# A change to a kernel

A Trainium2 kernel in raw Bass. Each change is traced through the code before it is run; then its result is given, and at the end why.

## The inputs

From the reference program:

~~~python
kernel_name = 'mk_vit_tower_cls_d1_tok_img1024_r4_2dd9b1'
~~~

The reference program's inputs, by name, type and shape:

~~~text
x: float32 [16, 3, 256, 256]
cls_tok: float32 [1, 1, 256]
L0_tok_scharr: float32 [2, 1, 3, 3]
L0_attn_W_qkv: float32 [256, 768]
L0_attn_W_out: float32 [256, 256]
L0_ffn_ln1_w: float32 [256]
L0_ffn_ln2_w: float32 [256]
L0_ffn_wqkv: float32 [384, 256]
L0_ffn_wo: float32 [256, 256]
L0_ffn_gate_w: float32 [8, 256]
L0_ffn_w13: float32 [8, 1024, 256]
L0_ffn_w2: float32 [8, 256, 512]
~~~

## The kernel

This version passes the check below. Parts that the changes do not touch are left out, as marked.

~~~python
from contextlib import ExitStack
import numpy as np
import concourse.bass as bass
from concourse import mybir
P = 128
ALU = mybir.AluOpType
ACT = mybir.ActivationFunctionType
AX = mybir.AxisListType
F32 = mybir.dt.float32
F32R = mybir.dt.float32r
BF16 = mybir.dt.bfloat16
I32 = mybir.dt.int32
U32 = mybir.dt.uint32
B, C3, HW = 16, 3, 256
D = 256
NT = HW // P
KT = D // P
NH, HD = 16, 16
NKV = 4
NE, FFN = 8, 512
FT = FFN // P
GRAY = (0.2989, 0.587, 0.114)
EPS = 1e-5
PAIRS = NH // 2
QC = P + 2
SC = QC + 2 * P + 2
KC = 2 * P + 2
TC = 3 * P
TOKENS = B * HW + 1
REGION = -(-(TOKENS + 2 * P) // P) * P
SLOTS = 2 * TOKENS
MT = -(-(SLOTS + NE * (P - 1)) // P)
MT += MT % 2
DUMP = NE * REGION
ITERS = B // 2
KV_HEADS = (NH, NKV)
K_TILES = (2, 1)
OWN_STEPS = 27
RT = B * NT + 1
def constants():
    k = np.arange(P)[:, None]
    m = np.arange(P)[None, :]
    shifts = np.stack([(k == m + dy - 1) for dy in range(3)], 1).astype(np.float32)
    ident = np.eye(P, dtype=np.float32)
    neg = np.float32(-1e30)
    q0, q1 = k, k + P
    s0, s1 = m, m + P
    cls = np.ones((P, 2), bool)
    def grow(ok):
        return np.where(ok, np.float32(0), neg)
    win = [lambda q, s: (s <= q) & (q - s < 128), lambda q, s: s <= q]
    ms, mt = [], []
    for a in range(2):
        see = win[a]
        c0 = cls & ((q0 + 1 < 128) if a == 0 else True)
        c1 = cls & (a == 1)
        ms.append(grow(np.concatenate([c0, see(q0, s0), c1, see(q1, s0), see(q1, s1)], 1)))
# ... lines 58 to 69 left out
    small[:, 42] = np.arange(P) == 0
    small[:, 43:45] = np.where(np.arange(P)[:, None] == 0, 0, DUMP + np.arange(P)[:, None] + P * np.arange(2))
    small[:, 45:53] = np.arange(8) * REGION
    small[:, 53:55] = -0.5
    small[:, 64:64 + MT] = np.arange(MT)
    return {"c_shift": shifts, "c_ident": ident, "c_masks": mask_s, "c_maskt": mask_t,
            "c_rope": rope, "c_prefix": prefix, "c_small": small}
def vit_tower(nc, x, cls_tok, scharr, wqkv1, wout1, ln1, ln2, wqkv2, wo2, gate, w13, w2,
              c_shift, c_ident, c_masks, c_maskt, c_rope, c_prefix, c_small, out):
    hs = nc.dram_tensor("hs", [DUMP + 2 * P, D], F32, kind="Internal").ap()
    ys = nc.dram_tensor("ys", [MT * P, D], F32, kind="Internal").ap()
    rs = nc.dram_tensor("rs", [B, P, NT * D], F32, kind="Internal").ap()
    qd = [nc.dram_tensor(f"qd{s}", [2, 2, P, 2 * P], F32, kind="Internal").ap() for s in range(2)]
    kd = [nc.dram_tensor(f"kd{s}", [2, 2, P, 2 * P], F32, kind="Internal").ap() for s in range(2)]
    md = [nc.dram_tensor(f"md{s}", [2 * NH, 2 * P], F32, kind="Internal").ap() for s in range(2)]
    sems = {}
    root = ExitStack()
    def sem(name):
        if name not in sems:
            sems[name] = root.enter_context(nc.semaphore(name))
        return sems[name]
    def sb(ctx, name, shape, dt=F32):
        return ctx.enter_context(nc.sbuf_tensor(name, shape, dt))
    with root:
        small = sb(root, "small", [P, 256])
        ident = sb(root, "ident", [P, P])
        idle = sb(root, "idle", [P, 4])
        route = sb(root, "route", [P, RT, 6])
        counts = sb(root, "counts", [P, NE])
        cls_res = sb(root, "cls_res", [P, D])
        bank = [root.enter_context(nc.psum_tensor(f"bank{n}", [P, 512], F32)) for n in range(8)]
        A = ExitStack()
# ... lines 102 to 170 left out
        M = ExitStack()
        w13s = sb(M, "w13s", [P, KT, NE, 2 * FFN])
        w2s = sb(M, "w2s", [P, FT, NE, D])
        lnm = sb(M, "lnm", [P, KT])
        nt = sb(M, "nt", [P, NE])
        gt = sb(M, "gt", [P, NE, 33])
        start = sb(M, "start", [P, NE])
        over = sb(M, "over", [P, NE, MT])
        tile_e = sb(M, "tile_e", [P, MT])
        tile_s = sb(M, "tile_s", [P, MT])
        tile_l = sb(M, "tile_l", [P, MT])
        cap = sb(M, "cap", [P, MT])
        tile_i = sb(M, "tile_i", [P, 2, MT], I32)
        zrow = sb(M, "zrow", [P, D])
        zposf = sb(M, "zposf", [P, 2, NE])
# ... lines 186 to 188 left out
        ypos = sb(M, "ypos", [P, RT, 2], I32)
        xt = [sb(M, f"xt{n}", [P, D]) for n in range(2)]
        xT = [sb(M, f"xT{n}", [P, KT, P]) for n in range(2)]
        sg = [sb(M, f"sg{n}", [P, FFN]) for n in range(2)]
        gu = [sb(M, f"gu{n}", [P, FFN]) for n in range(2)]
        guT = [sb(M, f"guT{n}", [P, FT, P]) for n in range(2)]
        yo = [sb(M, f"yo{n}", [P, D]) for n in range(2)]
        fr = [sb(M, f"fr{n}", [P, NT, D]) for n in range(2)]
        fy = [sb(M, f"fy{n}", [P, NT, 2, D]) for n in range(2)]
        fw = [sb(M, f"fw{n}", [P, NT, 2]) for n in range(2)]
        fidx = [sb(M, f"fidx{n}", [P, NT, 2], I32) for n in range(2)]
        fo = [sb(M, f"fo{n}", [P, NT, D]) for n in range(2)]
        M.close()
        block = root.enter_context(nc.Block())
        G_STAGES = ["conv0", "conv1", "tr_y1", "q1", "k1", "v1", "mt1", "tr_o1", "out1",
                    "tr_y2", "qkv2a", "qkv2b", "tr_q2", "tr_k2", "mt2", "tr_o2", "out2",
                    "tr_x", "lgt", "rank"]
        G_USES = [(s, g) for s in range(2) for g in G_STAGES]
        assert len(G_USES) % 2 == 0
        def gbank(s, g):
            return bank[6 + G_USES.index((s, g)) % 2]
        def wait_apart(eng, which, value, col):
            eng.wait_ge(which, value)
            if eng is pool_engine[0]:
                return eng.tensor_tensor(idle[:, col:col + 1], small[:, 0:1], small[:, 0:1], ALU.add)
            else:
                return eng.memset(idle[:, col:col + 1], 0.0)
        pool_engine = []
        def written(i, s, g):
            return sem("g_written"), i * len(G_USES) + G_USES.index((s, g)) + 1
        def read_sem(s, g):
            return sem(f"bank{6 + G_USES.index((s, g)) % 2}_read")
        def read(i, s, g):
            return read_sem(s, g), i * (len(G_USES) // 2) + G_USES.index((s, g)) // 2 + 1
        def g_free(pe, i, s, g):
            pe.wait_ge(read_sem(s, g), i * (len(G_USES) // 2) + G_USES.index((s, g)) // 2)
        CLS = ["load", "shift_ok", "bn", "aggr", "var", "pow", "ln", "tr", "trc", "qkv", "kh", "kl", "vcopy",
               "kdma", "tro", "troc", "out", "res",
               "bn2", "aggr2", "var2", "pow2", "va2", "vb2", "pow2b", "y2", "hn2", "tr2", "tr2c", "qkv2", "qkv2c",
               "trk", "kh2", "kl2", "vcopy2", "kdma2", "tro2", "troc2", "out2", "x2", "res2",
               "bn3", "aggr3", "sq3", "var3", "pow3", "xn3", "tr3", "tr3c", "lgt", "lgtc",
               "max", "midx", "midf", "dif", "exp", "den", "w0", "w1", "oh0", "oh1", "cnt", "rank0", "pose", "posm",
               "posd", "posi", "scat"]
        def after(eng, name):
            eng.wait_ge(sem("cls"), CLS.index(name) + 1)
        def cstep(ins, name, check=[0]):
            ins.then_inc(sem("cls"), 1)
        Z = slots[0]
        @block.sync
        def _(sp):
            n_const = 0
            for dst, src in ((small[:], c_small), (ident[:], c_ident), (shift[:], c_shift), (rope[:], c_rope),
                             (w_qkv1[:], wqkv1), (w_out1[:], wout1), (w_qkv2[:], wqkv2), (w_out2[:], wo2),
                             (w_gate[:], gate), (lnw[:, 0], ln1), (lnw[:, 1], ln2),
# ... lines 243 to 258 left out
            for h in range(NH):
                for part, row in ((0, 0), (1, 16), (0, 32), (1, 48)):
                    src = Z.khl[(h % 8) * 16:(h % 8) * 16 + 16, part, h // 8, 0:2].bitcast(F32)
                    sp.dma_start(kst[0][row:row + 16, h, 0:2].bitcast(F32), src).then_inc(sem("kcls1"), 16)
            after(sp, "kl2")
            for h in range(NKV):
                for part, row in ((0, 0), (1, 16), (0, 32), (1, 48)):
                    src = Z.khl[h * 16:h * 16 + 16, part, 0, 0:2].bitcast(F32)
                    sp.dma_start(kst[1][row:row + 16, h, 0:2].bitcast(F32), src).then_inc(sem("kcls2"), 16)
            def load(i, s):
                z = slots[s]
                sp.wait_ge(sem("gray"), i * 2)
                for t in range(NT):
                    src = x[bass.ds(i * 2 + s, 1), :, t * P:(t + 1) * P, :].rearrange("o c p w -> p (o c) w")
                    sp.dma_start(z.xin[:, t], src).then_inc(sem(f"xin{s}"), 16)
            def halo(i, s):
                z = slots[s]
                sp.wait_ge(sem("gray"), i * 2 + s + 1)
                for dx in range(3):
                    sp.dma_start(z.halo[dx:dx + 1, 1], z.gray[P - 1:P, 0, dx:dx + HW]).then_inc(sem(f"halo{s}"), 16)
                    sp.dma_start(z.halo[3 + dx:4 + dx, 0], z.gray[0:1, 1, dx:dx + HW]).then_inc(sem(f"halo{s}"), 16)
            def stack(i, s, a):
# ... lines 281 to 288 left out
                sp.wait_ge(sem(f"qd{s}"), 16 * (2 * i + a + 1))
                for part, row in ((0, 0), (0, 16), (1, 32), (1, 48)):
                    sp.dma_start(qst[row:row + 16].bitcast(F32),
                                 qd[s][part].rearrange("m (h d) q -> d (m h) q", d=HD)).then_inc(sem(f"qst{a}{s}"), 16)
                sp.wait_ge(sem(f"kd{s}"), 16 * (2 * i + a + 1))
                for part, row in ((0, 0), (1, 16), (0, 32), (1, 48)):
                    src = kd[s][part].rearrange("m (h d) q -> d (m h) q", d=HD)[:, 0:KV_HEADS[a]]
                    sp.dma_start(kst[a][row:row + 16, :, 2:KC].bitcast(F32), src).then_inc(sem(f"kst{a}{s}"), 16)
            def maxrows(i, s, a):
                z = slots[s]
                sp.wait_ge(*read(i, s, f"mt{a + 1}"))
                sp.dma_start(md[s], z.mT[:]).then_inc(sem(f"md{s}"), 16)
                sp.wait_ge(sem(f"md{s}"), 16 * (2 * i + a + 1))
                sp.dma_start(qst[64:66].bitcast(F32), md[s].rearrange("(a h) q -> a h q", a=2))\
                    .then_inc(sem(f"mrow{a}{s}"), 16)
            def residual(i, s):
                z = slots[s]
                sp.wait_ge(sem("res"), i * 2 + s + 1)
                sp.dma_start(rs[bass.ds(i * 2 + s, 1)].rearrange("o p d -> p (o d)"),
                             z.res[:].rearrange("p t d -> p (t d)")).then_inc(sem(f"res_saved{s}"), 16)
            with sp.Fori(0, ITERS) as i:
                for s in range(2):
                    load(i, s)
                    halo(i, s)
                    for a in range(2):
                        stack(i, s, a)
                        maxrows(i, s, a)
                    residual(i, s)
            for s in range(2):
                sp.wait_ge(sem(f"scat{s}"), 64 * ITERS)
                sp.wait_ge(sem(f"res_saved{s}"), 16 * ITERS)
                sp.wait_ge(sem("routed"), B)
            sp.dma_start(lnm[:], ln2).then_inc(sem("lnm"), 16)
            for k in range(KT):
                sp.dma_start(w13s[:, k], w13[:, k]).then_inc(sem("w13"), 16)
            sp.dma_start(w2s[:], w2).then_inc(sem("w2"), 16)
            sp.wait_ge(sem("tile_i"), 1)
            sp.wait_ge(sem("zero"), 16 * 2 * NE)
            with sp.Fori(0, MT // 2) as j:
                for n in range(2):
                    sp.wait_ge(sem(f"tr_e{n}"), j)
                    row = sp.value_load(tile_i[0:1, 1, bass.ds(j * 2 + n, 1)], min_val=0, max_val=DUMP - P)
                    sp.dma_start(xt[n][:], hs[bass.ds(row, P), :]).then_inc(sem(f"xt{n}"), 16)
                for n in range(2):
                    sp.wait_ge(sem(f"yo{n}"), j + 1)
                    sp.dma_start(ys[bass.ds((j * 2 + n) * P, P), :], yo[n][:]).then_inc(sem(f"ys{n}"), 16)
            for n in range(2):
                sp.wait_ge(sem(f"ys{n}"), 16 * (MT // 2))
            sp.dma_start(zrow[0:1, 0:1], small[0:1, 0:1]).then_inc(sem("ys_all"), 16)
            with sp.Fori(0, ITERS) as i:
                for s in range(2):
                    sp.wait_ge(sem(f"fo{s}"), i)
                    sp.dma_start(fr[s][:].rearrange("p t d -> p (t d)"),
                                 rs[bass.ds(i * 2 + s, 1)].rearrange("o p d -> p (o d)")).then_inc(sem(f"fr{s}"), 16)
                for s in range(2):
                    sp.wait_ge(sem(f"fo{s}"), i + 1)
                    for t in range(NT):
                        dst = out[bass.ds(i * 2 + s, 1), 1 + t * P:1 + (t + 1) * P, :].rearrange("o p d -> p (o d)")
                        sp.dma_start(dst, fo[s][:, t]).then_inc(sem(f"stored{s}"), 16)
            sp.wait_ge(sem("cls_out"), 1)
            sp.dma_start(out[:, 0, :], fo[0][0:B, 0]).then_inc(sem("stored0"), 16)
            sp.wait_ge(sem("stored0"), 32 * ITERS + 16)
            sp.wait_ge(sem("stored1"), 32 * ITERS)
        @block.gpsimd
        def _(pool):
# ... lines 354 to 366 left out
            def rsqrt(ins, outs, ready, done):
                pool.wait_ge(*ready)
                pool.tensor_tensor(outs, ins, small[:, 53:54].broadcast_to([P, ins.shape[1]]), ALU.pow).then_inc(*done)
# ... lines 370 to 375 left out
            for k in range(2):
                pool.indirect_dma_start(out=hs, out_offset=bass.IndirectOffsetOnAxis(ap=Z.pos[:, 0, k:k + 1], axis=0),
                                        in_=Z.xn[:, 0], in_offset=None).then_inc(sem("cls_scat"), 16)
            def rope_half(i, s):
# ... lines 380 to 391 left out
            def class_value(i, s, a):
                z = slots[s]
                pool.wait_ge(sem(f"pcls{a}"), i * 2 + s + 1)
                for t in range(NT):
                    pool.tensor_tensor(z.ocls[:, t], vc[a][:], z.pcls[:, t].unsqueeze(2).broadcast_to([P, NH, HD + 1]),
                                       ALU.mult).then_inc(sem(f"ocls{a}"), 1)
            def scatter(i, s):
                z = slots[s]
                wait_apart(pool, sem("pos"), i * 2 + s + 1, 1)
                for t in range(NT):
                    for k in range(2):
                        pool.indirect_dma_start(
                            out=hs, out_offset=bass.IndirectOffsetOnAxis(ap=z.pos[:, t, k:k + 1], axis=0),
                            in_=z.xn[:, t], in_offset=None).then_inc(sem(f"scat{s}"), 16)
# ... lines 406 to 422 left out
            def gather(s, t, k, done):
                pool.indirect_dma_start(out=fy[s][:, t, k], out_offset=None, in_=ys,
                                        in_offset=bass.IndirectOffsetOnAxis(ap=fidx[s][:, t, k:k + 1], axis=0))\
                    .then_inc(done, 16)
# ... lines 427 to 437 left out
        def _(act):
            act.wait_ge(sem("const"), 16 * 14)
            def ccopy(dst, src, name, before):
                after(act, before)
                act.activation(dst, src, ACT.Copy).then_inc(sem("cls"), 1)
            fb = bank[6]
            for (name, before) in (("trc", "tr"), ("troc", "tro"), ("tr2c", "tr2"), ("qkv2c", "qkv2"),
                                   ("troc2", "tro2"), ("tr3c", "tr3")):
                if name == "qkv2c":
                    ccopy(Z.qkv[:, 0], fb[:, 0:384], name, before)
                else:
                    ccopy(Z.yT[:, :, 0:P], fb[:, 0:2 * P], name, before)
            after(act, "dif")
            act.activation(Z.ew[:, 0, 0:1], Z.ew[:, 0, 0:1], ACT.Exp).then_inc(sem("cls"), 1)
            def edges(i, s):
                z = slots[s]
                act.wait_ge(*written(i, s, "conv0"))
                act.activation(z.h0[:], gbank(s, "conv0")[:], ACT.Abs, scale=0.5).then_inc(read_sem(s, "conv0"), 1)
                act.wait_ge(*written(i, s, "conv1"))
                act.activation(z.tmp[:], gbank(s, "conv1")[:], ACT.Abs, scale=0.5).then_inc(read_sem(s, "conv1"), 1)
            def take(i, s, g, dst, src, scale=1.0):
                act.wait_ge(*written(i, s, g))
                act.activation(dst, src, ACT.Copy, scale=scale).then_inc(read_sem(s, g), 1)
            def high(i, s, a, g, key, dst, src, scale):
                act.wait_ge(*written(i, s, g))
                act.activation(dst, src, ACT.Copy, scale=scale).then_inc(sem(f"{key}hi{a}"), 1)
            def attention(i, s, a):
                z = slots[s]
# ... lines 466 to 468 left out
                for p in range(PAIRS):
# ... lines 470 to 472 left out
                    for u in range(2):
                        src = bank[2 * (p % 2) + u][:, 0:TC]
                        ins = act.activation(prob[p % 2][:, u], src, ACT.Exp)
                    ins.then_inc(sem(f"exp{a}"), 1)
            with act.Fori(0, ITERS) as i:
                for s in range(2):
                    z = slots[s]
# ... lines 480 to 483 left out
                    high(i, s, 0, "k1", "k", z.khl[:, 0], full("k1"), 1.0)
                    act.wait_ge(*written(i, s, "v1"))
                    for t in range(NT):
                        ins = act.activation(z.v[0][:, t, :, 0:HD],
                                             full("v1")[:, t].rearrange("p (h d) -> p h d", h=NH), ACT.Copy)
                    ins.then_inc(read_sem(s, "v1"), 1)
                    attention(i, s, 0)
                    take(i, s, "tr_o1", z.yT[:], full("tr_o1"))
                    take(i, s, "tr_y2", z.yT[:], full("tr_y2"))
                    for t, g in enumerate(("qkv2a", "qkv2b")):
                        take(i, s, g, z.qkv[:, t].rearrange("p h d -> p (h d)"), gbank(s, g)[:, 0:384])
                    high(i, s, 1, "tr_q2", "q", z.qhl[:, 0], full("tr_q2"), 0.25)
                    high(i, s, 1, "tr_k2", "k", z.khl[0:64, 0, 0], gbank(s, "tr_k2")[0:64, 0:256], 1.0)
                    attention(i, s, 1)
                    take(i, s, "tr_o2", z.yT[:], full("tr_o2"))
                    take(i, s, "tr_x", z.yT[:], full("tr_x"))
                    act.wait_ge(sem("dtop"), i * 2 + s + 1)
                    act.activation(z.ew[:, :, 0], z.ew[:, :, 0], ACT.Exp).then_inc(sem("etop"), 1)
            with act.Fori(0, MT // 2) as j:
                for n in range(2):
                    act.wait_ge(sem(f"tr_e{n}"), j + 1)
                    act.wait_ge(sem(f"up{n}"), j)
                    act.activation(xT[n][:], bank[0][:, 0:2 * P], ACT.Copy).then_inc(sem(f"xT{n}"), 1)
                    act.wait_ge(sem(f"up{n}"), j + 1)
                    act.activation(sg[n][:], bank[2 + 2 * n][:], ACT.Silu).then_inc(sem(f"silu{n}"), 1)
                    act.wait_ge(sem(f"tr_g{n}"), j + 1)
                    act.activation(guT[n][:], bank[6][:], ACT.Copy).then_inc(sem(f"guT{n}"), 1)
        @block.tensor
        def _(pe):
            pe.wait_ge(sem("const"), 16 * 14)
            def transpose_blocks(dst, src, cols):
                return pe.transpose(dst, src, ident[:])
            def cmm(name, before, groups):
                after(pe, before)
                for dst, pairs in groups:
                    for n, (lt, rh) in enumerate(pairs):
                        ins = pe.matmul(dst, lt, rh, start=(n == 0), stop=(n == len(pairs) - 1))
                ins.then_inc(sem("cls"), 1)
            def ctr(name, before, src, cols=(P, P)):
                after(pe, before)
                for n, c in enumerate(cols):
                    ins = pe.transpose(fb[0:c, n * P:(n + 1) * P], src[:, n * P:n * P + c], ident[:])
                ins.then_inc(sem("cls"), 1)
            fb, fc, fd = bank[6], bank[7], bank[4]
            fk = [(Z.yT[:, k, 0:P]) for k in range(KT)]
            ctr("tr", "ln", Z.y[:, 0])
# ... lines 530 to 538 left out
            after(pe, "qkv2c")
            pe.transpose(fd[0:64, 0:P], Z.qkv[:, 0, 16:20, :].rearrange("p h d -> p (h d)"), ident[:])\
                .then_inc(sem("cls"), 1)
            ctr("tro2", "kdma2", Z.tmp[:, 0])
# ... lines 543 to 552 left out
            def conv(i, s):
                z = slots[s]
                for f in range(2):
# ... lines 556 to 558 left out
                    for dx in range(3):
                        pe.matmul(gbank(s, f"conv{f}")[:], band[:, f, dx], z.gray[:, :, dx:dx + HW],
                                  start=(dx == 0), stop=False)
                    if f == 0:
                        pe.wait_ge(sem(f"halo{s}"), 16 * 6 * (i + 1))
                    pe.matmul(gbank(s, f"conv{f}")[:], edgew[:, f], z.halo[:], start=False, stop=True)\
                        .then_inc(sem("g_written"), 1)
            def tr(i, s, g, src, ready):
                g_free(pe, i, s, g)
                pe.wait_ge(sem(ready), i * 2 + s + 1)
                for k in range(KT):
                    for t in range(NT):
                        c = k * 2 * P + t * P
                        ins = pe.transpose(gbank(s, g)[:, c:c + P], src[:, t, k * P:(k + 1) * P], ident[:])
                ins.then_inc(sem("g_written"), 1)
            def project_T(i, s, g, w, c0):
                g_free(pe, i, s, g)
                for m in range(2):
                    for k in range(KT):
                        ins = pe.matmul(gbank(s, g)[:, m * 2 * P:(m + 1) * 2 * P],
                                        w[:, k, c0 + m * P:c0 + (m + 1) * P], slots[s].yT[:, k],
                                        start=(k == 0), stop=(k == KT - 1))
                ins.then_inc(sem("g_written"), 1)
            def project(i, s, g, w, c0):
                g_free(pe, i, s, g)
                for t in range(NT):
                    for k in range(KT):
                        ins = pe.matmul(gbank(s, g)[:, t * D:(t + 1) * D], slots[s].yT[:, k, t * P:(t + 1) * P],
                                        w[:, k, c0:c0 + D], start=(k == 0), stop=(k == KT - 1))
                ins.then_inc(sem("g_written"), 1)
            def attention(i, s, a):
# ... lines 590 to 613 left out
                def values(p):
                    pe.wait_ge(sem(f"exp{a}"), (i * 2 + s) * PAIRS + p + 1)
                    for u in range(2):
                        h = 2 * p + u
                        w = prob[p % 2][:, u]
                        c = slice(h * (HD + 1), (h + 1) * (HD + 1))
                        pe.matmul(bank[4][:, c], w[:, 0:P], z.v[a][:, 0, h // rep], start=True, stop=True)
                        pe.matmul(bank[5][:, c], w[:, P:2 * P], z.v[a][:, 0, h // rep], start=True, stop=False)
                        ins = pe.matmul(bank[5][:, c], w[:, 2 * P:TC], z.v[a][:, 1, h // rep], start=False, stop=True)
                    ins.then_inc(sem(f"pv{a}"), 1)
# ... lines 624 to 629 left out
                for p in range(PAIRS):
# ... lines 631 to 634 left out
                    for u in range(2):
                        h = 2 * p + u
                        o = bank[2 * (p % 2) + u]
                        pe.matmul(o[:, 0:TC], identb[:], mask_t[:, a], start=True, stop=False)
                        pe.matmul(o[:, 0:2 * P], kst[a][0:66, h // rep, 2:P + 2], qst[0:66, h], start=False, stop=False)
                        ins = pe.matmul(o[:, 2 * P:TC], kst[a][0:66, h // rep, P + 2:KC], qst[0:66, h, P:2 * P],
                                        start=False, stop=True)
                    ins.then_inc(sem(f"st{a}"), 1)
                    if p >= 1:
                        values(p - 1)
                values(PAIRS - 1)
            with pe.Fori(0, ITERS) as i:
                for s in range(2):
                    z = slots[s]
# ... lines 649 to 670 left out
                    for m in range(2):
                        for t in range(NT):
                            ins = pe.transpose(gbank(s, "tr_q2")[:, m * 2 * P + t * P:m * 2 * P + (t + 1) * P],
                                               rot[:, t, m * P:(m + 1) * P], ident[:])
                    ins.then_inc(sem("g_written"), 1)
                    pe.wait_ge(sem("const"), 16 * 14)
                    g_free(pe, i, s, "tr_k2")
                    for t in range(NT):
                        ins = pe.transpose(gbank(s, "tr_k2")[0:64, t * P:(t + 1) * P], rot[:, t, D:D + 64], ident[:])
                    ins.then_inc(sem("g_written"), 1)
                    attention(i, s, 1)
# ... lines 682 to 685 left out
                    pe.wait_ge(*read(i, s, "tr_x"))
                    g_free(pe, i, s, "lgt")
                    for t in range(NT):
                        for k in range(KT):
                            ins = pe.matmul(gbank(s, "lgt")[:, t * NE:(t + 1) * NE], z.yT[:, k, t * P:(t + 1) * P],
                                            w_gate[:, k], start=(k == 0), stop=(k == KT - 1))
                    ins.then_inc(sem("g_written"), 1)
                    g_free(pe, i, s, "rank")
                    pe.wait_ge(sem("pick"), i * 2 + s + 1)
                    gb = gbank(s, "rank")
                    pe.matmul(gb[:, 0:NE], prefix[:, 0], z.pick[:, 0], start=True, stop=True)
                    for c, ops in ((1, ((0, 1), (1, 0))), (2, ((1, 1), (1, 0)))):
                        first = prefix[:, 0] if c == 1 else prefix[:, 1]
                        pe.matmul(gb[:, c * NE:(c + 1) * NE], first, z.pick[:, 1], start=True, stop=False)
                        ins = pe.matmul(gb[:, c * NE:(c + 1) * NE], prefix[:, 1], z.pick[:, 0], start=False, stop=True)
                    ins.then_inc(sem("g_written"), 1)
            pe.wait_ge(sem("w13_scaled"), KT * NE)
            pe.wait_ge(sem("w2"), 16)
            with pe.Fori(0, MT // 2) as j:
                for n in range(2):
                    e = pe.value_load(tile_i[0:1, 0, bass.ds(j * 2 + n, 1)], min_val=0, max_val=NE - 1)
                    pe.wait_ge(sem(f"xt{n}"), 16 * (j + 1))
                    pe.wait_ge(sem(f"xT{1 - n}"), j + n)
                    for k in range(KT):
                        ins = pe.transpose(bank[0][:, k * P:(k + 1) * P], xt[n][:, k * P:(k + 1) * P], ident[:])
                    ins.then_inc(sem(f"tr_e{n}"), 1)
                    pe.wait_ge(sem(f"xT{n}"), j + 1)
                    pe.wait_ge(sem(f"gu{n}"), j)
                    for half in range(2):
                        for k in range(KT):
                            ins = pe.matmul(bank[2 + 2 * n + half][:], xT[n][:, k],
                                            w13s[:, k, bass.ds(e, 1), half * FFN:(half + 1) * FFN],
                                            start=(k == 0), stop=(k == KT - 1))
                    ins.then_inc(sem(f"up{n}"), 1)
                    pe.wait_ge(sem(f"gu{n}"), j + 1)
                    pe.wait_ge(sem(f"guT{1 - n}"), j + n)
                    for f in range(FT):
                        ins = pe.transpose(bank[6][:, f * P:(f + 1) * P], gu[n][:, f * P:(f + 1) * P], ident[:])
                    ins.then_inc(sem(f"tr_g{n}"), 1)
                    pe.wait_ge(sem(f"guT{n}"), j + 1)
                    pe.wait_ge(sem(f"yo{1 - n}"), j + n)
                    for f in range(FT):
                        ins = pe.matmul(bank[7][:, 0:D], guT[n][:, f], w2s[:, f, bass.ds(e, 1), :],
                                        start=(f == 0), stop=(f == FT - 1))
                    ins.then_inc(sem(f"down{n}"), 1)
        @block.vector
        def _(dve):
            dve.wait_ge(sem("const"), 16 * 14)
            chain = [0]
            def link(ins):
                chain[0] += 1
                ins.then_inc(sem("dve_chain"), 1)
                dve.wait_ge(sem("dve_chain"), chain[0])
            dve.tensor_copy(mask_s[:].rearrange("p a c -> p (a c)"), stage[:, 0:2 * SC]).then_inc(sem("mask_s_cast"), 1)
            dve.tensor_copy(identb[:], ident[:]).then_inc(sem("masks"), 1)
            dve.wait_ge(sem("stage2"), 16)
            dve.tensor_copy(mask_t[:].rearrange("p a c -> p (a c)"), stage[:, 0:2 * TC]).then_inc(sem("mask_t_cast"), 1)
            dve.wait_ge(sem("stage3"), 16)
            dve.tensor_copy(prefix[:].rearrange("p a c -> p (a c)"), stage[:, 0:2 * P]).then_inc(sem("masks"), 2)
            for f in range(2):
                for dx in range(3):
                    link(dve.tensor_scalar(band[:, f, dx], shift[:, 0], taps[:, f, 0, dx:dx + 1], None, ALU.mult))
                    for dy in range(1, 3):
# ... lines 749 to 761 left out
            def d(name, f, *args, **kw):
                dve.wait_ge(c, CLS.index(name))
                f(*args, **kw).then_inc(c, 1)
            def cstats(x, n):
                d("bn" + n, dve.bn_stats, Z.bn[:, 0], x)
                d("aggr" + n, dve.bn_aggr, Z.st[:, 0], Z.bn[:, 0])
            cstats(Z.h0[:, 0], "")
            d("var", dve.tensor_scalar, Z.va[:, 0:1], Z.st[:, 0, 1:2], EPS, None, ALU.add)
            d("ln", dve.tensor_scalar, Z.y[:, 0], Z.h0[:, 0], Z.st[:, 0, 0:1], Z.rstd[:, 0:1], ALU.subtract, ALU.mult)
            kps = bank[4][:, 0:2 * P].rearrange("p (m q) -> p m q", m=2)[:, :, 0:2]
            d("kh", dve.tensor_copy, Z.khl[:, 0, :, 0:2], kps)
            d("kl", dve.tensor_tensor, Z.khl[:, 1, :, 0:2], kps, Z.khl[:, 0, :, 0:2].bitcast(F32), ALU.subtract)
            vps = bank[7][:, 0:D].rearrange("p (h d) -> p h d", h=NH)
            d("vcopy", dve.tensor_copy, vc[0][:, :, 0:HD], vps)
            d("kdma", dve.tensor_copy, Z.tmp[:, 0].rearrange("p (h d) -> p h d", h=NH), vc[0][:, :, 0:HD])
            d("res", dve.tensor_tensor, Z.h0[:, 0], Z.h0[:, 0], bank[7][:, 0:D], ALU.add)
            cstats(Z.h0[:, 0], "2")
            d("var2", dve.tensor_scalar, Z.va[:, 0:1], Z.st[:, 0, 1:2], EPS, None, ALU.add)
# ... lines 780 to 782 left out
            d("hn2", dve.tensor_scalar, Z.hn[:, 0], Z.y[:, 0], Z.rr[:, 0:1], None, ALU.mult)
            kps2 = bank[4][0:64, 0:2]
            dve.wait_ge(sem("kcls1"), 16 * 4 * NH)
            d("kh2", dve.tensor_copy, Z.khl[0:64, 0, 0, 0:2], kps2)
# ... lines 787 to 789 left out
            d("kdma2", dve.tensor_copy, Z.tmp[:, 0].rearrange("p (h d) -> p h d", h=NH), vc[1][:, :, 0:HD])
            d("x2", dve.tensor_tensor, Z.y[:, 0], Z.y[:, 0], bank[7][:, 0:D], ALU.add)
            d("res2", dve.tensor_tensor, cls_res[:], Z.y[:, 0], Z.h0[:, 0], ALU.add)
            cstats(Z.y[:, 0], "3")
# ... lines 794 to 819 left out
            def made(s, name):
                place[s, name] = len(place) + 1
                return sem("vector_own"), 1
            def own(i, s, name):
                return sem("vector_own"), i * own_count + place[s, name]
            def gray(i, s):
                z = slots[s]
                dve.wait_ge(sem(f"xin{s}"), 32 * (i + 1))
                g = z.gray[:, :, 1:HW + 1]
                dve.wait_ge(sem(f"halo{s}"), 96 * i)
                dve.tensor_scalar(g, z.xin[:, :, 0], GRAY[0], None, ALU.mult).then_inc(*made(s, "g1"))
                dve.wait_ge(*own(i, s, "g1"))
                dve.scalar_tensor_tensor(out=g, in0=z.xin[:, :, 1], scalar=GRAY[1], in1=g, op0=ALU.mult,
                                         op1=ALU.add).then_inc(*made(s, "g2"))
                dve.wait_ge(*own(i, s, "g2"))
                dve.scalar_tensor_tensor(out=g, in0=z.xin[:, :, 2], scalar=GRAY[2], in1=g, op0=ALU.mult,
                                         op1=ALU.add).then_inc(sem("gray"), 1)
            def stats(i, s, n, x, ready):
                z = slots[s]
                dve.wait_ge(*ready)
                for t in range(NT):
                    ins = dve.bn_stats(z.bn[:, t], x[:, t])
                ins.then_inc(*made(s, f"bn{n}"))
                wait_apart(dve, *own(i, s, f"bn{n}"), 0)
                for t in range(NT):
                    ins = dve.bn_aggr(z.st[:, t], z.bn[:, t])
                ins.then_inc(*made(s, f"st_{n}"))
                dve.wait_ge(*own(i, s, f"st_{n}"))
            def lowpart(i, s, a, g, key, dst, src, hi, scale):
                dve.wait_ge(sem(f"{key}hi{a}"), i * 2 + s + 1)
                dve.scalar_tensor_tensor(out=dst, in0=src, scalar=scale, in1=hi.bitcast(F32), op0=ALU.mult,
                                         op1=ALU.subtract).then_inc(read_sem(s, g), 1)
# ... lines 852 to 880 left out
            def batch(i, s):
# ... lines 882 to 986 left out
                dve.scalar_tensor_tensor(out=z.posf[:], in0=z.ro[:, :, 0:2], scalar=float(REGION), in1=z.ro[:, :, 2:4],
                                         op0=ALU.mult, op1=ALU.add).then_inc(*made(s, "posf"))
                dve.tensor_copy(route[:, bass.ds((i * 2 + s) * NT, NT), :], z.ro[:]).then_inc(sem("routed"), 1)
                dve.wait_ge(*own(i, s, "posf"))
                dve.tensor_copy(z.pos[:], z.posf[:]).then_inc(sem("pos"), 1)
            with dve.Fori(0, ITERS) as i:
                for s in range(2):
                    batch(i, s)
# ... lines 995 to 1009 left out
            dve.tensor_copy(zpos[:], zposf[:]).then_inc(sem("zpos"), 1)
            link(dve.tensor_tensor(over[:], small[:, 64:64 + MT].unsqueeze(1).broadcast_to([P, NE, MT]),
                                   start[:].unsqueeze(2).broadcast_to([P, NE, MT]), ALU.is_ge))
            link(dve.tensor_reduce(tile_e[:], over[:, 1:NE].rearrange("p e j -> p j e"), AX.X, ALU.add))
            link(dve.tensor_tensor(over[:, 1:NE], over[:, 1:NE],
                                   nt[:, 0:NE - 1].unsqueeze(2).broadcast_to([P, NE - 1, MT]), ALU.mult))
            link(dve.tensor_reduce(tile_s[:], over[:, 1:NE].rearrange("p e j -> p j e"), AX.X, ALU.add))
            link(dve.tensor_tensor(tile_l[:], small[:, 64:64 + MT], tile_s[:], ALU.subtract))
            link(dve.tensor_scalar(cap[:], tile_e[:], -1000.0, 1000.0 * (NE - 1), ALU.mult, ALU.add))
            link(dve.tensor_scalar(cap[:], cap[:], nt[:, NE - 1:NE], None, ALU.add))
            link(dve.tensor_tensor(tile_l[:], tile_l[:], cap[:], ALU.min))
            link(dve.tensor_scalar(tile_l[:], tile_l[:], float(P), None, ALU.mult))
            link(dve.scalar_tensor_tensor(out=tile_l[:], in0=tile_e[:], scalar=float(REGION), in1=tile_l[:],
                                          op0=ALU.mult, op1=ALU.add))
            link(dve.tensor_copy(tile_i[:, 0], tile_e[:]))
            dve.tensor_copy(tile_i[:, 1], tile_l[:]).then_inc(sem("tile_i"), 1)
            link(dve.tensor_tensor(eqs[:].rearrange("p (t k) e -> p t k e", k=2),
                                   route[:, :, 0:2].unsqueeze(3).broadcast_to([P, RT, 2, NE]),
                                   small[:, 0:8].unsqueeze(1).unsqueeze(1).broadcast_to([P, RT, 2, NE]), ALU.is_equal))
            link(dve.tensor_tensor(eqs[:], eqs[:], start[:].unsqueeze(1).broadcast_to([P, RT * 2, NE]), ALU.mult))
            link(dve.tensor_reduce(yposf[:].rearrange("p t k -> p (t k)"), eqs[:], AX.X, ALU.add))
            link(dve.scalar_tensor_tensor(out=yposf[:], in0=yposf[:], scalar=float(P), in1=route[:, :, 2:4],
                                          op0=ALU.mult, op1=ALU.add))
            link(dve.tensor_copy(ypos[:], yposf[:]))
            dve.wait_ge(sem("lnm"), 16)
            dve.wait_ge(sem("w13"), 16 * KT)
            for k in range(KT):
                for e in range(NE):
                    dve.tensor_scalar(w13s[:, k, e], w13s[:, k, e], lnm[:, k:k + 1], None, ALU.mult)\
                        .then_inc(sem("w13_scaled"), 1)
            with dve.Fori(0, MT // 2) as j:
                for n in range(2):
                    dve.wait_ge(sem(f"silu{n}"), j + 1)
                    dve.wait_ge(sem(f"tr_g{n}"), j)
                    dve.tensor_tensor(gu[n][:], sg[n][:], bank[3 + 2 * n][:], ALU.mult).then_inc(sem(f"gu{n}"), 1)
                    dve.wait_ge(sem(f"down{n}"), j + 1)
                    dve.wait_ge(sem(f"ys{n}"), 16 * j)
                    dve.tensor_copy(yo[n][:], bank[7][:, 0:D]).then_inc(sem(f"yo{n}"), 1)
            def combine(s, t, dst, res, tag, count):
                dve.scalar_tensor_tensor(out=dst, in0=fy[s][:, t, 0], scalar=fw[s][:, t, 0:1], in1=res,
                                         op0=ALU.mult, op1=ALU.add).then_inc(sem(tag), 1)
                dve.wait_ge(sem(tag), count)
                return dve.scalar_tensor_tensor(out=dst, in0=fy[s][:, t, 1], scalar=fw[s][:, t, 1:2], in1=dst,
                                                op0=ALU.mult, op1=ALU.add)
            with dve.Fori(0, ITERS) as i:
                for s in range(2):
                    dve.wait_ge(sem(f"fy{s}"), 64 * i)
                    dve.wait_ge(sem(f"fo{s}"), i)
                    dve.tensor_copy(fidx[s][:], ypos[:, bass.ds((i * 2 + s) * NT, NT), :]).then_inc(sem(f"fidx{s}"), 1)
                    dve.tensor_copy(fw[s][:], route[:, bass.ds((i * 2 + s) * NT, NT), 4:6]).then_inc(sem(f"fw{s}"), 1)
                for s in range(2):
                    dve.wait_ge(sem(f"fw{s}"), i + 1)
                    dve.wait_ge(sem(f"fy{s}"), 64 * (i + 1))
                    dve.wait_ge(sem(f"fr{s}"), 16 * (i + 1))
                    dve.wait_ge(sem(f"stored{s}"), 32 * i)
                    for t in range(NT):
                        ins = combine(s, t, fo[s][:, t], fr[s][:, t], f"half{s}", i * 2 + t + 1)
                    ins.then_inc(sem(f"fo{s}"), 1)
            dve.tensor_copy(fidx[0][:, 0], ypos[0:P, RT - 1]).then_inc(sem("cls_fi"), 1)
# ... lines 1069 to 1075 left out
def kernel(**inputs):
    import concourse.bacc as _bacc
    from concourse import mybir as _mybir
    from concourse.bass_utils import run_bass_kernel_spmd as _run
    g = {k: np.asarray(v) for k, v in inputs.items()}
    def rows(a, k):
        return np.ascontiguousarray(a.reshape(k, P, -1).transpose(1, 0, 2))
    arrays = {
        "x": g["x"], "cls_tok": g["cls_tok"], "scharr": g["L0_tok_scharr"],
# ... lines 1085 to 1088 left out
        "gate": rows(g["L0_ffn_gate_w"].T, KT),
        "w13": np.ascontiguousarray(g["L0_ffn_w13"].transpose(2, 0, 1).reshape(KT, P, NE, 2 * FFN).transpose(1, 0, 2, 3)),
        "w2": np.ascontiguousarray(g["L0_ffn_w2"].transpose(2, 0, 1).reshape(FT, P, NE, D).transpose(1, 0, 2, 3)),
    }
    arrays.update(constants())
    nc = _bacc.Bacc("TRN2", target_bir_lowering=False, num_devices=1)
    in_map, args = {}, []
    for name, a in arrays.items():
        a = np.ascontiguousarray(a)
        in_map[f"in_{name}"] = a
        args.append(nc.dram_tensor(f"in_{name}", a.shape, _mybir.dt.from_np(a.dtype), kind="ExternalInput").ap())
    args.append(nc.dram_tensor("out_0", (B, HW + 1, D), _mybir.dt.float32, kind="ExternalOutput").ap())
    vit_tower(nc, *args)
    r = _run(nc, [in_map], core_ids=[0])
    return r.results[0]["out_0"]
~~~

## The check

Each version is built for the chip and then run in the instruction-level simulator with its race detector on. The run must end, and the outputs must be finite and agree with the reference within bounds. A version can fail by a data race, a semaphore race, a deadlock, NaN or inf, wrong values, a read of memory that it has not written, or a refusal by the build. The simulator fills memory that was never written with NaN and refuses most reads of bytes that still belong to an earlier tile.

## Change 1, to the kernel above

~~~diff
--- before.py
+++ after.py
@@ -31,6 +31,7 @@
 SLOTS = 2 * TOKENS
 MT = -(-(SLOTS + NE * (P - 1)) // P)
 MT += MT % 2
+EPAIRS = (MT - 4) // 2
 DUMP = NE * REGION
 ITERS = B // 2
 KV_HEADS = (NH, NKV)
@@ -214,6 +215,8 @@
             else:
                 return eng.memset(idle[:, col:col + 1], 0.0)
         pool_engine = []
+        def tile(t):
+            return slice(t, t + 1) if isinstance(t, int) else bass.ds(t, 1)
         def written(i, s, g):
             return sem("g_written"), i * len(G_USES) + G_USES.index((s, g)) + 1
         def read_sem(s, g):
@@ -324,14 +327,30 @@
             sp.dma_start(w2s[:], w2).then_inc(sem("w2"), 16)
             sp.wait_ge(sem("tile_i"), 1)
             sp.wait_ge(sem("zero"), 16 * 2 * NE)
-            with sp.Fori(0, MT // 2) as j:
-                for n in range(2):
-                    sp.wait_ge(sem(f"tr_e{n}"), j)
-                    row = sp.value_load(tile_i[0:1, 1, bass.ds(j * 2 + n, 1)], min_val=0, max_val=DUMP - P)
-                    sp.dma_start(xt[n][:], hs[bass.ds(row, P), :]).then_inc(sem(f"xt{n}"), 16)
-                for n in range(2):
-                    sp.wait_ge(sem(f"yo{n}"), j + 1)
-                    sp.dma_start(ys[bass.ds((j * 2 + n) * P, P), :], yo[n][:]).then_inc(sem(f"ys{n}"), 16)
+            def tile_in(t, n):
+                row = sp.value_load(tile_i[0:1, 1, t], min_val=0, max_val=DUMP - P)
+                sp.dma_start(xt[n][:], hs[bass.ds(row, P), :]).then_inc(sem(f"xt{n}"), 16)
+            def tile_out(t, n):
+                sp.wait_ge(sem("yo"), t + 1)
+                sp.dma_start(ys[bass.ds(t * P, P), :], yo[n][:]).then_inc(sem(f"ys{n}"), 16)
+            def move(t, n, load=True):
+                if load:
+                    sp.wait_ge(sem("tr_e"), t + 2)
+                    tile_in(tile(t + 3), 1 - n)
+                tile_out(t - 1, 1 - n)
+            for t in range(2):
+                tile_in(tile(t), t)
+            sp.wait_ge(sem("tr_e"), 1)
+            tile_in(tile(2), 0)
+            move(1, 1)
+            move(2, 0)
+            with sp.Fori(0, EPAIRS - 1) as j:
+                move(j * 2 + 3, 1)
+                move(j * 2 + 4, 0)
+            move(MT - 3, 1, load=False)
+            move(MT - 2, 0, load=False)
+            move(MT - 1, 1, load=False)
+            tile_out(MT - 1, 1)
             for n in range(2):
                 sp.wait_ge(sem(f"ys{n}"), 16 * (MT // 2))
             sp.dma_start(zrow[0:1, 0:1], small[0:1, 0:1]).then_inc(sem("ys_all"), 16)
@@ -499,15 +518,30 @@
                     take(i, s, "tr_x", z.yT[:], full("tr_x"))
                     act.wait_ge(sem("dtop"), i * 2 + s + 1)
                     act.activation(z.ew[:, :, 0], z.ew[:, :, 0], ACT.Exp).then_inc(sem("etop"), 1)
-            with act.Fori(0, MT // 2) as j:
-                for n in range(2):
-                    act.wait_ge(sem(f"tr_e{n}"), j + 1)
-                    act.wait_ge(sem(f"up{n}"), j)
-                    act.activation(xT[n][:], bank[0][:, 0:2 * P], ACT.Copy).then_inc(sem(f"xT{n}"), 1)
-                    act.wait_ge(sem(f"up{n}"), j + 1)
-                    act.activation(sg[n][:], bank[2 + 2 * n][:], ACT.Silu).then_inc(sem(f"silu{n}"), 1)
-                    act.wait_ge(sem(f"tr_g{n}"), j + 1)
-                    act.activation(guT[n][:], bank[6][:], ACT.Copy).then_inc(sem(f"guT{n}"), 1)
+            def expert_copy_in(t, n):
+                act.wait_ge(sem("tr_e"), t + 1)
+                act.activation(xT[n][:], bank[0][:, 0:2 * P], ACT.Copy).then_inc(sem("xT"), 1)
+            def expert_hidden_T(t, n):
+                act.wait_ge(sem("tr_g"), t + 1)
+                act.activation(guT[n][:], bank[6][:], ACT.Copy).then_inc(sem("guT"), 1)
+            def expert_silu(t, n):
+                act.wait_ge(sem("up"), t + 1)
+                act.activation(sg[n][:], bank[2 + 2 * n][:], ACT.Silu).then_inc(sem("silu"), 1)
+            def expert_step(t, n, ahead=True):
+                expert_hidden_T(t - 1, 1 - n)
+                expert_silu(t, n)
+                if ahead:
+                    expert_copy_in(t + 1, 1 - n)
+            expert_copy_in(0, 0)
+            expert_silu(0, 0)
+            expert_copy_in(1, 1)
+            expert_step(1, 1)
+            expert_step(2, 0)
+            with act.Fori(0, EPAIRS) as j:
+                expert_step(j * 2 + 3, 1)
+                expert_step(j * 2 + 4, 0)
+            expert_step(MT - 1, 1, ahead=False)
+            expert_hidden_T(MT - 1, 1)
         @block.tensor
         def _(pe):
             pe.wait_ge(sem("const"), 16 * 14)
@@ -701,33 +735,51 @@
                     ins.then_inc(sem("g_written"), 1)
             pe.wait_ge(sem("w13_scaled"), KT * NE)
             pe.wait_ge(sem("w2"), 16)
-            with pe.Fori(0, MT // 2) as j:
-                for n in range(2):
-                    e = pe.value_load(tile_i[0:1, 0, bass.ds(j * 2 + n, 1)], min_val=0, max_val=NE - 1)
-                    pe.wait_ge(sem(f"xt{n}"), 16 * (j + 1))
-                    pe.wait_ge(sem(f"xT{1 - n}"), j + n)
+            def expert_of(t):
+                return pe.value_load(tile_i[0:1, 0, t], min_val=0, max_val=NE - 1)
+            def turn_tokens(t, n, buffer_use):
+                pe.wait_ge(sem(f"xt{n}"), 16 * buffer_use)
+                for k in range(KT):
+                    ins = pe.transpose(bank[0][:, k * P:(k + 1) * P], xt[n][:, k * P:(k + 1) * P], ident[:])
+                ins.then_inc(sem("tr_e"), 1)
+            def up(t, n):
+                e = expert_of(tile(t))
+                pe.wait_ge(sem("xT"), t + 1)
+                for half in range(2):
                     for k in range(KT):
-                        ins = pe.transpose(bank[0][:, k * P:(k + 1) * P], xt[n][:, k * P:(k + 1) * P], ident[:])
-                    ins.then_inc(sem(f"tr_e{n}"), 1)
-                    pe.wait_ge(sem(f"xT{n}"), j + 1)
-                    pe.wait_ge(sem(f"gu{n}"), j)
-                    for half in range(2):
-                        for k in range(KT):
-                            ins = pe.matmul(bank[2 + 2 * n + half][:], xT[n][:, k],
-                                            w13s[:, k, bass.ds(e, 1), half * FFN:(half + 1) * FFN],
-                                            start=(k == 0), stop=(k == KT - 1))
-                    ins.then_inc(sem(f"up{n}"), 1)
-                    pe.wait_ge(sem(f"gu{n}"), j + 1)
-                    pe.wait_ge(sem(f"guT{1 - n}"), j + n)
-                    for f in range(FT):
-                        ins = pe.transpose(bank[6][:, f * P:(f + 1) * P], gu[n][:, f * P:(f + 1) * P], ident[:])
-                    ins.then_inc(sem(f"tr_g{n}"), 1)
-                    pe.wait_ge(sem(f"guT{n}"), j + 1)
-                    pe.wait_ge(sem(f"yo{1 - n}"), j + n)
-                    for f in range(FT):
-                        ins = pe.matmul(bank[7][:, 0:D], guT[n][:, f], w2s[:, f, bass.ds(e, 1), :],
-                                        start=(f == 0), stop=(f == FT - 1))
-                    ins.then_inc(sem(f"down{n}"), 1)
+                        ins = pe.matmul(bank[2 + 2 * n + half][:], xT[n][:, k],
+                                        w13s[:, k, bass.ds(e, 1), half * FFN:(half + 1) * FFN],
+                                        start=(k == 0), stop=(k == KT - 1))
+                ins.then_inc(sem("up"), 1)
+            def turn_hidden(t, n):
+                pe.wait_ge(sem("gu"), t + 1)
+                for f in range(FT):
+                    ins = pe.transpose(bank[6][:, f * P:(f + 1) * P], gu[n][:, f * P:(f + 1) * P], ident[:])
+                ins.then_inc(sem("tr_g"), 1)
+            def down(t, n):
+                e = expert_of(tile(t))
+                pe.wait_ge(sem("guT"), t + 1)
+                for f in range(FT):
+                    ins = pe.matmul(bank[(1, 7)[n]][:, 0:D], guT[n][:, f], w2s[:, f, bass.ds(e, 1), :],
+                                    start=(f == 0), stop=(f == FT - 1))
+                ins.then_inc(sem("down"), 1)
+            def expert_step(t, n, buffer_use):
+                turn_hidden(t - 1, 1 - n)
+                up(t, n)
+                if buffer_use is not None:
+                    turn_tokens(t + 1, 1 - n, buffer_use)
+                down(t - 1, 1 - n)
+            turn_tokens(0, 0, 1)
+            up(0, 0)
+            turn_tokens(1, 1, 1)
+            expert_step(1, 1, 2)
+            expert_step(2, 0, 2)
+            with pe.Fori(0, EPAIRS) as j:
+                expert_step(j * 2 + 3, 1, j + 3)
+                expert_step(j * 2 + 4, 0, j + 3)
+            expert_step(MT - 1, 1, None)
+            turn_hidden(MT - 1, 1)
+            down(MT - 1, 1)
         @block.vector
         def _(dve):
             dve.wait_ge(sem("const"), 16 * 14)
@@ -1037,14 +1089,27 @@
                 for e in range(NE):
                     dve.tensor_scalar(w13s[:, k, e], w13s[:, k, e], lnm[:, k:k + 1], None, ALU.mult)\
                         .then_inc(sem("w13_scaled"), 1)
-            with dve.Fori(0, MT // 2) as j:
-                for n in range(2):
-                    dve.wait_ge(sem(f"silu{n}"), j + 1)
-                    dve.wait_ge(sem(f"tr_g{n}"), j)
-                    dve.tensor_tensor(gu[n][:], sg[n][:], bank[3 + 2 * n][:], ALU.mult).then_inc(sem(f"gu{n}"), 1)
-                    dve.wait_ge(sem(f"down{n}"), j + 1)
-                    dve.wait_ge(sem(f"ys{n}"), 16 * j)
-                    dve.tensor_copy(yo[n][:], bank[7][:, 0:D]).then_inc(sem(f"yo{n}"), 1)
+            def hidden(t, n):
+                dve.wait_ge(sem("silu"), t + 1)
+                dve.tensor_tensor(gu[n][:], sg[n][:], bank[3 + 2 * n][:], ALU.mult).then_inc(sem("gu"), 1)
+            def expert_out(t, n, stored=None):
+                dve.wait_ge(sem("down"), t + 1)
+                if stored is not None:
+                    dve.wait_ge(sem(f"ys{n}"), 16 * stored)
+                dve.tensor_copy(yo[n][:], bank[(1, 7)[n]][:, 0:D]).then_inc(sem("yo"), 1)
+            hidden(0, 0)
+            hidden(1, 1)
+            expert_out(0, 0)
+            hidden(2, 0)
+            expert_out(1, 1)
+            with dve.Fori(0, EPAIRS) as j:
+                hidden(j * 2 + 3, 1)
+                expert_out(j * 2 + 2, 0, j + 1)
+                hidden(j * 2 + 4, 0)
+                expert_out(j * 2 + 3, 1, j + 1)
+            hidden(MT - 1, 1)
+            expert_out(MT - 2, 0, EPAIRS + 1)
+            expert_out(MT - 1, 1, EPAIRS + 1)
             def combine(s, t, dst, res, tag, count):
                 dve.scalar_tensor_tensor(out=dst, in0=fy[s][:, t, 0], scalar=fw[s][:, t, 0:1], in1=res,
                                          op0=ALU.mult, op1=ALU.add).then_inc(sem(tag), 1)
~~~

### Trace

1. Hunks in order.
 - Constants: `EPAIRS = (MT - 4) // 2`.
 - Helper `tile(t)`: a slice for an int, `bass.ds` for a loop expression.
 - SP: the tile loop becomes `tile_in`, `tile_out` and `move` with a peeled head and tail. It touches xt0/xt1, yo0/yo1, `tile_i`, hs, ys and semaphores tr_e, yo, xt{n}, ys{n}.
 - ACT: copy of bank 0 to xT, Silu from banks 2/4 to sg, copy of bank 6 to guT; semaphores tr_e, xT, up, silu, tr_g, guT.
 - PE: `turn_tokens`, `up`, `turn_hidden`, `down`, pipelined; down now uses banks 1 and 7.
 - DVE: `hidden` and `expert_out`, pipelined; semaphores silu, gu, down, ys{n}, yo.

2. Constants. TOKENS = 16*256 + 1 = 4097 and SLOTS = 8194. MT = ceil((8194 + 8*127)/128) = ceil(9210/128) = 72, already even. EPAIRS = 34. On PE and ACT the loop j = 0..33 covers t = 3..70; the head covers 0, 1, 2 and the tail 71. All 72 tiles have compute.

3. Are all 72 tiles loaded on SP? `for t in range(2): tile_in(tile(t), t)` loads tile 0 into xt0 and tile 1 into xt1. After `sp.wait_ge(sem("tr_e"), 1)`, `tile_in(tile(2), 0)` loads tile 2 into xt0. Then `move(1, 1)` waits for tr_e >= 3 and runs `tile_in(tile(t + 3), 1 - n)`: tile 4 into xt0. `move(2, 0)` waits for tr_e >= 4 and loads tile 5 into xt1. The loop has EPAIRS - 1 = 33 trips: j = 0 loads tiles 6 and 7, j = 16 (t = 35, 36) loads 38 and 39, j = 32 (t = 67, 68) loads 70 and 71. The tail has `load=False`. So the loads are 0, 1, 2, 4, 5, ..., 71. Tile 3 has none: slot 0 gets 36 loads, slot 1 only 35 (1, 5, 7, ..., 71).

4. What does PE expect? `turn_tokens(0, 0, 1)` waits for xt0 >= 16, and `turn_tokens(1, 1, 1)` for xt1 >= 16. `expert_step(1, 1, 2)` calls `turn_tokens(2, 0, 2)`, waiting for xt0 >= 32, which tile 2's load supplies. `expert_step(2, 0, 2)` calls `turn_tokens(3, 1, 2)`, waiting for xt1 >= 32. The second load into xt1 is the one in `move(2, 0)`.

5. Can `move(2, 0)` issue it? Its first line is `sp.wait_ge(sem("tr_e"), t + 2)`, that is 4. The only increments of tr_e are `ins.then_inc(sem("tr_e"), 1)` in `turn_tokens`, one per call. Calls for tiles 0, 1 and 2 give 3; the fourth comes from `turn_tokens(3, 1, 2)`, which stands behind xt1 >= 32. At that point xt1 is 16 from tile 1. SP waits for PE's fourth increment, and PE waits for SP's second load of slot 1. Neither has another source, so this is a cycle on every schedule.

6. Is that point reached, or does something stop earlier?
 - SP in `move(1, 1)` needs tr_e >= 3. PE gives it after `up(1, 1)` and `turn_tokens(2, 0, 2)`; neither depends on ys. `up(1)` needs xT >= 2, from `expert_copy_in(1, 1)`; `turn_hidden(0, 0)` needs gu >= 1, from `hidden(0, 0)` after `expert_silu(0, 0)`. All are met.
 - `tile_out(0, 0)` then needs yo >= 1, from `expert_out(0, 0)` after down >= 1. PE runs `down(0, 0)` in `expert_step(1, 1, 2)`, needing guT >= 1, which ACT supplies at the start of its `expert_step(1, 1)`. Met.
 SP then arrives at `move(2, 0)`, and PE at `turn_tokens(3, 1, 2)` after `turn_hidden(1, 1)` and `up(2, 0)`.

7. Could a race be reported in the trips before the stall?
 - Bank 0: tile 1's transposes follow `up(0, 0)`, which waited for xT >= 1, so ACT had read the bank; tile 2's follow `up(1, 1)`, which waited for xT >= 2.
 - xT[0] for tile 2: ACT waits for tr_e >= 3, after `up(0, 0)` in PE order. The Trainium skill's TensorE page says matmuls start and complete in program order.
 - Banks 2 and 3 for `up(2, 0)`: `turn_hidden(1, 1)` had waited for gu >= 2, and `hidden(1, 1)` waits for silu >= 2. Silu of tile 0 precedes that of tile 1 on ACT, and PE had itself waited for gu >= 1, so both banks are read.
 - Bank 6: `turn_hidden(1, 1)` follows `down(0, 0)`, which waited for guT >= 1.
 - gu[0] for tile 2: silu 3 follows up 3, which follows tile 0's transposes on PE. sg[0] is rewritten after up >= 3, behind gu >= 2.
 - Banks 1 and 7 each have one down before the stall: tile 0 in bank 1; tile 1's `down(1, 1)` stands after the blocked call and is never issued.
 - xt0: tile 2's load waits for tr_e >= 1 and tile 4's for tr_e >= 3, after the transposes that read it. One load per slot is in flight.
 No conflict appears.

8. Operands and names. xT, up, yo and the other shared semaphores each have increments from one engine only, so no wait can be met by a different producer. The transposes and matmuls keep their shapes, bank 1 is a [P, 512] fp32 bank and 256 columns fit it. No SBUF is added. A refusal by the build on these lines has no support.

9. Later places, briefly. `expert_out(2, 0, 1)` waits for ys0 >= 16, from tile 0's store; `expert_out(70, 0, 35)` waits for 560, the 35 even stores 0..68. These counts agree. Had the run gone on, xt1 would also fall one load short of the 36 that tile 71 asks for (16*36 = 576), since `expert_step(70, 0, 36)` waits for it.

10. Weighing. The missing load of tile 3 into xt1 makes a certain cycle between SP at tr_e >= 4 and PE at xt1 >= 32, reached after the first tiles. No earlier race was found. The forecast is a deadlock.

Verdict before the run: it deadlocks (chance of passing: 2 in 100).

### Result

The version deadlocked.

~~~text
DeadlockException: Deadlock detected!
simulate(): machine quiescent with 11 timeline(s) still parked — deadlock:
  Core 0: PE waits for SP, SP waits for PE.
  The program has branches, so an instruction said to be still to come may never run.
  Core 0: PE is stuck at I-2397 (Matmult, kernel.py:743): xt1 (Sem147) is 16 and must be >= 32. SP I-402 (DMACopy, kernel.py:332) would add 16, but comes 4 instructions after I-390, where SP is stuck; 1 more instruction would add to it.
  Core 0: SP is stuck at I-390 (TensorLoad, kernel.py:331): tr_e (Sem148) is 3 and must be >= 4. PE I-2398 (Matmult, kernel.py:743) would add 1, but comes 1 instruction after I-2397, where PE is stuck; 2 more instructions would add to it.
  Core 0: ACT is stuck at I-1121 (Activation, kernel.py:523): tr_e (Sem148) is 3 and must be >= 4. PE I-2398 (Matmult, kernel.py:743) would add 1, but comes 1 instruction after I-2397, where PE is stuck; 2 more instructions would add to it.
  Core 0: DVE is stuck at I-3753 (TensorCopy, kernel.py:1099): down (Sem226) is 1 and must be >= 2. PE I-2436 (Matmult, kernel.py:763) would add 1, but comes 12 instructions after I-2397, where PE is stuck; 4 more instructions would add to it.
  Core 0: PL is stuck at 
~~~

## Trying a fix

Steps 3 to 5 hold: PE's `xt1` is 16 against 32 in `turn_tokens(3, 1, 2)`, and SP's `tr_e` is 3 against 4 in `move(2, 0)`. ACT and DVE wait behind PE; the PL line is cut. Tile 3 needs its own load into `xt1`, after `tr_e` reaches 2.

~~~diff
--- before.py
+++ after.py
@@ -343,4 +343,6 @@
             sp.wait_ge(sem("tr_e"), 1)
             tile_in(tile(2), 0)
+            sp.wait_ge(sem("tr_e"), 2)
+            tile_in(tile(3), 1)
             move(1, 1)
             move(2, 0)
~~~

Tile 3's load gives `xt1` 32 before `move(2, 0)`, so PE can issue the fourth `tr_e` increment. Each slot then gets 36 loads, ending at tiles 70 and 71. The new wait stands after tile 1's transposes, so it neither overwrites live data nor shares `xt1` with a load in flight. Banks 1 and 7 are protected through `hidden(t)`, which follows `expert_out(t - 2)`. The remaining risk is later trips and left-out lines never reached before. Chance of passing: 91 in 100.

The patched version passed the check.

The run confirms that the added load of tile 3 breaks the cycle and that later trips and left-out lines reveal no second fault in the check; the patched version was not run on a chip. It cures the fault. The wait for `tr_e` at 2 adds no needless order, because tile 1's transposes must have read `xt1` first. No overlap and no part of the change is given up, and no printed line shows another place to mend.

## Why change 1 failed

The rule is that a wait can never be met when the increments it lacks all stand behind that wait, directly or through another engine's wait. It follows from the code, and the Trainium skill's page on debugging hangs lists unsatisfiable semaphore waits as a cause, so a chip would stall too (not run). Before the change, SP's loop loaded both `xt0` and `xt1` on every trip, so no tile was skipped.

The trace in hindsight. Steps 3 to 5 decided it, and they hold.

Step 7 is false in "Banks 1 and 7 each have one down before the stall": bank 1 has one, for tile 0, and bank 7 has none, as the same sentence goes on to imply and as `down` at 1 confirms. The verdict does not rest on it.

The failing run reported no earlier fault. The later short count in step 9 is the same omission, which the patched version fills. No deciding step rested on left-out lines.

To carry over. When a double-buffered load loop is peeled or given a longer prefetch distance, list every tile that the prologue and the first trips load, per slot. Then compare each slot's count with the consumer's first waits.
